# A change to a kernel

A Trainium2 kernel in raw Bass. Each change is traced through the code before it is run; then its result is given, and at the end why.

## The inputs

From the reference program:

~~~python
kernel_name = 'mk_conv_preact_d2_conv_nhwc1024_r4_ba72b6'
~~~

The reference program's inputs, by name, type and shape:

~~~text
x: float32 [8, 16, 16, 256]
L0_conv_w_qkv0: float32 [256, 768]
L0_conv_w_out0: float32 [256, 256]
L0_conv_w_qkv1: float32 [256, 768]
L0_conv_w_out1: float32 [256, 256]
L1_conv_Wq: float32 [256, 256]
L1_conv_bq: float32 [256]
L1_conv_Wk: float32 [256, 256]
L1_conv_bk: float32 [256]
L1_conv_Wv: float32 [256, 256]
L1_conv_bv: float32 [256]
L1_conv_Wo: float32 [256, 256]
L1_conv_bo: float32 [256]
L1_conv_sigma: float32 [1]
~~~

## The kernel

This version passes the check below. Parts that the changes do not touch are left out, as marked.

~~~python
import concourse.bass as bass
from concourse import mybir
from contextlib import ExitStack
FP32 = mybir.dt.float32
FP32R = mybir.dt.float32r
INT32 = mybir.dt.int32
ALU = mybir.AluOpType
ACT = mybir.ActivationFunctionType
AX = mybir.AxisListType
BATCHES, SIDE, DIM = 8, 16, 256
TOKENS = SIDE * SIDE
P = 128
TT = TOKENS // P
CC = DIM // P
# ... lines 15 to 35 left out
def build(nc, x, w_qkv0, w_out0, w_qkv1, w_out1, wq, bq, wk, bk, wv, bv, wo, bo, sigma, out):
    with ExitStack() as ctx:
        def sb(name, shape, dt=FP32):
            return ctx.enter_context(nc.sbuf_tensor(name, shape, dt))
        def sem(name):
            return ctx.enter_context(nc.semaphore(name))
# ... lines 42 to 92 left out
        rstd, nbias = [t[:, 0, :] for t in coef], [t[:, 1, :] for t in coef]
        xn = [sb(f"xn{k}", [P, CC, TOKENS]) for k in range(2)]
# ... lines 95 to 128 left out
        bank = [ctx.enter_context(nc.psum_tensor(f"bank{i}", [P, 512], FP32)) for i in range(8)]
# ... lines 130 to 140 left out
        t_late, vp_late, at_late = [wqkv_in[:, i // CC, i % CC, 0:2 * DIM].rearrange("p (c n) -> p c n", c=CC) for i in range(3)]
        proj_bank, q_bank = [bank[0], bank[2], bank[4], bank[5]], [bank[7], bank[0]]
        norm_bank = [bank[1], bank[6]]
        first_bank = [bank[0], bank[3]]
        fold_bank, values_fold_bank, first_q_bank = bank[7], bank[1], bank[7]
        xt_first = attn
        vp_banks, at_bank, pv_bank = [bank[6], bank[7]], bank[7], bank[1]
        x_loaded, x_half_loaded, stored = sem("x_loaded"), sem("x_half_loaded"), sem("stored")
        w_loaded = [sem(f"w_loaded{i}") for i in range(2)]
        qk_loaded, first_half_ready = sem("qk_loaded"), sem("first_half_ready")
        wout_loaded, l1_loaded, bias_loaded = sem("wout_loaded"), sem("l1_loaded"), sem("bias_loaded")
        iota_done, const_step, consts_ready = sem("iota_done"), sem("const_step"), sem("consts_ready")
        blank_ready = sem("blank_ready")
        head_ready = sem("head_ready")
        w_hi_done, w_split = sem("w_hi_done"), sem("w_split")
        fold_ready, fold_hi_done, fold_split = sem("fold_ready"), sem("fold_hi_done"), sem("fold_split")
        wot_ready, wot_done, bias_step = sem("wot_ready"), sem("wot_done"), sem("bias_step")
        r_split = sem("r_split")
        xt_ready = [sem(f"xt_ready{k}") for k in range(2)]
        norm_step = [sem(f"norm_step{k}") for k in range(2)]
        mv_cleared = sem("mv_cleared")
        var_ready = [sem(f"var_ready{k}") for k in range(2)]
# ... lines 163 to 168 stand in the diff
        kv_proj, kv_taken = sem("kv_proj"), sem("kv_taken")
        v_cleared, v_placed = sem("v_cleared"), [sem(f"v_placed{axis}") for axis in range(2)]
        q_proj, q_taken = sem("q_proj"), sem("q_taken")
        pe_waited = sem("pe_waited")
        kv_ready, o_ready = sem("kv_ready"), sem("o_ready")
        kv_masked, kv_masked_act = sem("kv_masked"), sem("kv_masked_act")
        o_even_done, o_done, ot_ready = sem("o_even_done"), sem("o_done"), sem("ot_ready")
        o_hi_done, o_lo_done = sem("o_hi_done"), sem("o_lo_done")
        y_ready, x1_ready, x1b_ready = sem("y_ready"), sem("x1_ready"), sem("x1b_ready")
        t_ready, t_hi_done, t_lo_done = sem("t_ready"), sem("t_hi_done"), sem("t_lo_done")
        row_done = sem("row_done")
        vp_ready, vp_hi_done, vp_lo_done = sem("vp_ready"), sem("vp_hi_done"), sem("vp_lo_done")
        s_ready, logits_done, max_ready = sem("s_ready"), sem("logits_done"), sem("max_ready")
        exp_done, sums_inverted = sem("exp_done"), sem("sums_inverted")
        soft_step, attn_ready = sem("soft_step"), sem("attn_ready")
        at_ready, at_hi_done, at_lo_done = sem("at_ready"), sem("at_hi_done"), sem("at_lo_done")
        pv_ready, out_ready = sem("pv_ready"), sem("out_ready")
        last_o_taken = sem("last_o_taken")
        late_t_taken, late_v_taken, late_at_taken = sem("late_t_taken"), sem("late_v_taken"), sem("late_at_taken")
        late_max, late_exp, late_inverse, half_stored = sem("late_max"), sem("late_exp"), sem("late_inverse"), sem("half_stored")
        x1_half, last_norm, last_hi, last_split = sem("x1_half"), sem("last_norm"), sem("last_hi"), sem("last_split")
        last_t_ready, last_t_taken, last_v_taken = sem("last_t_ready"), sem("last_t_taken"), sem("last_v_taken")
# ... lines 191 to 257 left out
        def _(pool):
# ... lines 259 to 261 left out
            def turn(b):
# ... lines 263 to 265 left out
                for c in range(CC):
                    pool.tensor_tensor(xt_lo[:, c, :].rearrange("p (w h) -> p w h", w=SIDE), by_axis(xn[0][:, c, :], 0),
# ... lines 268 to 285 left out
            def add_bias(b):
                pool.wait_ge(x1_ready, b + 1)
                pool.wait_ge(out_ready, b)
                for t in range(TT):
                    last = pool.tensor_tensor(x1b[:, t, :], x1[:, t, :], bias_out[:, :], ALU.add)
# ... lines 291 to 299 left out
            def weights(b):
                pool.wait_ge(sums_inverted, b + 1)
                pool.tensor_tensor(attn[:, :, :], exp_col[:, :, :], inv_sum[:, 1, :].unsqueeze(2).broadcast_to([P, TT, TOKENS]), ALU.mult)
                pool.tensor_tensor(row_weights[:, :, :], exp_row[:, :, :], inv_sum[:, 0, :].unsqueeze(2).broadcast_to([P, TT, P]),
                                   ALU.mult).then_inc(soft_step, 1)
                pool.wait_ge(soft_step, b + 1)
                for t in range(TT):
                    own = attn[:, t, t * P:(t + 1) * P]
                    last = pool.tensor_tensor(own, row_weights[:, t, :], own, ALU.add)
# ... lines 309 to 320 left out
            for t in range(TT):
                last = pool.tensor_tensor(x1b_last[:, t, :], x1[:, t, :], bias_out[:, :], ALU.add)
            last.then_inc(x1b_ready, 1)
            inverse_root(1, LAST)
            for t in range(TT):
                pool.wait_ge(late_inverse, t + 1)
                pool.tensor_tensor(attn[:, t, :], exp_col[:, t, :], inv_sum[:, 1, t:t + 1].broadcast_to([P, TOKENS]), ALU.mult)
                pool.tensor_tensor(row_weights[:, t, :], exp_row[:, t, :], inv_sum[:, 0, t:t + 1].broadcast_to([P, P]), ALU.mult
                                   ).then_inc(soft_step, 1)
                pool.wait_ge(soft_step, LAST + t)
                own = attn[:, t, t * P:(t + 1) * P]
                last = pool.tensor_tensor(own, row_weights[:, t, :], own, ALU.add)
            last.then_inc(attn_ready, 1)
        @block.scalar
        def _(act):
            act.dma_start(x_in[:, 1, :], x_dram[0, P:TOKENS, :]).then_inc(x_half_loaded, 16)
            act.dma_start(wl1[:, 1, :, :], wk.rearrange("(c p) n -> p c n", p=P)).then_inc(qk_loaded, 16)
            for axis, w in ((1, w_qkv1), (0, w_qkv0)):
                act.dma_start(wqkv_in[:, axis, 1, :], w[P:DIM, :]).then_inc(w_loaded[axis], 16)
            act.dma_start(wl1[:, 2, :, :], wv.rearrange("(c p) n -> p c n", p=P)).then_inc(l1_loaded, 16)
            act.dma_start(wout_in[:, 1, :, :], w_out1.rearrange("(c p) n -> p c n", p=P)).then_inc(wout_loaded, 16)
            def normalise(k, b):
                act.wait_ge(coef_ready[k], b + 1)
# ... lines 344 to 350 stand in the diff
            def take_kv(b, i):
                axis, t = tile_of(i)
                src = proj_bank[i]
                act.wait_ge(kv_proj, TILES * b + i + 1)
                act.activation(k_v[:, axis, t, :, :].rearrange("p i d -> p (i d)"), src[:, :], ACT.Copy).then_inc(kv_taken, 1)
            def place_rest(b):
                act.wait_ge(kv_taken, TILES * (b + 1))
                for s in range(BY_SYNC, SEQS):
                    tokens = slice(s * SIDE, (s + 1) * SIDE)
                    act.dma_start(v_wide[tokens, 0, :, s % NEAR, :], k_v[tokens, 0, :, 1, :]).then_inc(v_placed[0], 16)
            def take_q(b, i, scale=1.0, bank=None):
                act.wait_ge(q_proj, 2 * b + i + 1)
                act.activation(q[:, 1 - i, :, :].rearrange("p c n -> p (c n)"), (bank or q_bank[i])[:, :], ACT.Copy, scale=scale).then_inc(q_taken, 1)
            def mask_kv(b, axis):
                act.wait_ge(kv_ready, 2 * b + 2 - axis)
                for head in range(FOUR // HEAD):
                    own = slice(head % 2 * HEAD, (head % 2 + 1) * HEAD)
                    last = act.activation(kv[axis][:, 1, :, :, :, head // 2, own].rearrange("p t c s e -> p (t c s) e"),
                                          kv_bank[1][:, :].rearrange("p (a e) -> p a e", e=PAIR)[:, :, own], ACT.Copy,
                                          scale=head_scale[:, head:head + 1])
                last.then_inc(kv_masked_act, 1)
            def take_even(b, axis):
                act.wait_ge(o_ready, 2 * b + 2 - axis)
                for r in range(HALVES):
                    src = qkv_bank[r][:, :].rearrange("p (m s a) -> p m s a", m=TT * CC, s=2)
                    act.activation(o_even[:, r, :, :], src[:, :, 0, :], ACT.Copy, scale=parity[:, 0:1]).then_inc(o_even_done, 1)
            def split_o(b, axis, banks=ot_bank):
                act.wait_ge(ot_ready, 2 * b + 2 - axis)
                for c in range(CC):
                    last = act.activation(by_axis(o_hi[:, axis, c, :], axis),
                                          banks[1 - axis][:, c * TOKENS:(c + 1) * TOKENS].rearrange("p (s i) -> p s i", s=SIDE), ACT.Copy)
                last.then_inc(o_hi_done, 1)
            def exponentials(b, t):
                act.wait_ge(max_ready, b + 1)
                act.activation(exp_row[:, t, :], log_row[:, t, :], ACT.Exp, bias=neg_max[:, 0, t:t + 1],
                               accum_out=exp_sum[:, 0, t:t + 1])
                act.activation(exp_col[:, t, :], log_col[:, t, :], ACT.Exp, bias=neg_max[:, 1, t:t + 1],
                               accum_out=exp_sum[:, 1, t:t + 1]).then_inc(exp_done, 1)
            def split_attn(b, src=at_bank):
                act.wait_ge(at_ready, b + 1)
                act.activation(at_hi[:, :, :, :].rearrange("p j i q -> p (j i q)"), src[:, :], ACT.Copy).then_inc(at_hi_done, 1)
            def high_t(b):
                act.wait_ge(t_ready, b + 1)
                for c in range(CC):
                    last = act.activation(t_hi[:, c, :], t_bank[:, c * TOKENS:(c + 1) * TOKENS], ACT.Identity, bias=c1[:, c:c + 1])
                last.then_inc(t_hi_done, 1)
            def high_values(b, t):
# ... lines 398 to 405 stand in the diff
                take_even(b, 0)
                split_o(b, 1)
                take_kv(b + 1, 0)
                take_kv(b + 1, 1)
                split_o(b, 0)
                exponentials(b - 1, 0)
                exponentials(b - 1, 1)
                take_q(b + 1, 0)
            def project(b, far):
                if far:
                    normalise(0, b + 2)
                take_kv(b + 1, 2)
                take_kv(b + 1, 3)
                split_attn(b - 1)
                if not far:
                    place_rest(b + 1)
                take_q(b + 1, 1)
                normalise(1, b)
                mask_kv(b + 1, 1)
            def high_q(axis):
                act.wait_ge(w_loaded[axis], 32)
                act.activation(wqkv_hi[:, axis, :, 0:DIM], wqkv_in[:, axis, :, 0:DIM], ACT.Copy, scale=DIM ** -0.5)
            def high_kv(axis):
                act.activation(wqkv_hi[:, axis, :, DIM:3 * DIM], wqkv_in[:, axis, :, DIM:3 * DIM], ACT.Copy).then_inc(w_hi_done, 1)
            act.wait_ge(const_step, 1)
            act.activation(head_f[:, :], head_i[:, :], ACT.Copy).then_inc(head_ready, 1)
            def normalise_first():
                act.wait_ge(coef_ready[0], 1)
                act.activation(xn[0][:, 0, :], first_bank[0][:, 0:TOKENS], ACT.Identity,
                               bias=nbias[0][:, 0:1], scale=rstd[0][:, 0:1]).then_inc(xn_ready[0], 1)
            def place_first():
                act.wait_ge(v_cleared, 2)
                act.wait_ge(kv_taken, TT)
                for s in range(NEAR):
                    tokens = slice(s * SIDE, (s + 1) * SIDE)
                    act.dma_start(v_wide[tokens, 1, :, s % NEAR, :], k_v[tokens, 1, :, 1, :]).then_inc(v_placed[1], 16)
            def high_out():
                act.wait_ge(wout_loaded, 32)
                act.activation(wout_hi[:, :, :, :].rearrange("p a c n -> p (a c n)"),
                               wout_in[:, :, :, :].rearrange("p a c n -> p (a c n)"), ACT.Copy).then_inc(w_hi_done, 1)
            def high_fold(dst, step, src=y_bank):
                act.wait_ge(fold_ready, step)
                act.activation(dst[:, :, 0:DIM], src[:, :].rearrange("p (c n) -> p c n", c=CC), ACT.Copy).then_inc(fold_hi_done, 1)
# ... lines 449 to 458 left out
            take_kv(0, 3)
            act.wait_ge(kv_taken, TILES)
            for s in range(SEQS - FEW, SEQS):
                tokens = slice(s * SIDE, (s + 1) * SIDE)
                act.dma_start(v_wide[tokens, 0, :, s % NEAR, :], k_v[tokens, 0, :, 1, :]).then_inc(v_placed[0], 16)
            act.wait_ge(consts_ready, 2)
            take_q(0, 0, DIM ** -0.5, first_q_bank)
            mask_kv(0, 1)
            take_q(0, 1, DIM ** -0.5, first_q_bank)
            high_out()
            take_even(0, 1)
            mask_kv(0, 0)
            normalise(0, 1)
            take_even(0, 0)
            split_o(0, 1)
            take_kv(1, 0)
            take_q(1, 0)
            take_kv(1, 1)
            split_o(0, 0)
            take_kv(1, 2)
            normalise(0, 2)
            take_kv(1, 3)
            high_fold(wvo_hi, 3, values_fold_bank)
            mask_kv(1, 1)
            take_q(1, 1)
            normalise(1, 0)
            with act.Fori(1, LAST - 1) as b:
                attention(b)
                project(b, True)
            attention(LAST - 1)
            project(LAST - 1, False)
            take_even(LAST, 1)
            mask_kv(LAST, 0)
            split_o(LAST, 1, [bank[0], None])
            act.wait_ge(t_ready, LAST)
            for c in range(CC):
                last = act.activation(t_late[:, c, :], t_bank[:, c * TOKENS:(c + 1) * TOKENS], ACT.Identity, bias=c1[:, c:c + 1])
            last.then_inc(late_t_taken, 1)
            take_even(LAST, 0)
            act.wait_ge(ot_ready, 2 * BATCHES)
            act.activation(by_axis(o_last[:, 0, :], 0), bank[3][:, 0:TOKENS].rearrange("p (s i) -> p s i", s=SIDE), ACT.Copy
                           ).then_inc(last_o_taken, 1)
            for t in range(TT):
                act.wait_ge(vp_ready, TT * (LAST - 1) + t + 1)
                act.activation(vp_late[:, t, :], vp_banks[t][:, 0:DIM], ACT.Copy).then_inc(late_v_taken, 1)
            act.wait_ge(coef_ready[1], BATCHES)
            act.wait_ge(s_ready, TT * LAST)
            act.activation(xn[1][:, 0, :], last_x_bank[0][:, 0:TOKENS], ACT.Identity, bias=nbias[1][:, 0:1], scale=rstd[1][:, 0:1]
                           ).then_inc(last_norm, 1)
            act.wait_ge(last_norm, 1)
            act.activation(xn_hi[1][:, 0, :], xn[1][:, 0, :], ACT.Copy).then_inc(last_hi, 1)
# ... lines 510 to 540 left out
        def _(dve):
# ... lines 542 to 560 left out
            def statistics(k, b, banks=None):
                banks = banks or [norm_bank[k]] * CC
# ... lines 563 to 570 left out
                last.then_inc(norm_step[k], 1)
            def group_variance(k, b):
                dve.wait_ge(norm_step[k], STEPS * b + 2)
                dve.transpose(turned_mv[k][:, 0:2, :], mv[k][:, :, :]).then_inc(norm_step[k], 1)
                dve.wait_ge(norm_step[k], STEPS * b + 3)
                dve.tensor_reduce(group_sum[k][:, :], turned_mv[k][:, 0, :].rearrange("p (g i) -> p g i", g=GROUPS), AX.X, ALU.add
                                  ).then_inc(norm_step[k], 1)
                dve.wait_ge(norm_step[k], STEPS * b + 4)
                dve.scalar_tensor_tensor(off_mean[k][:, :].rearrange("p (g i) -> p g i", g=GROUPS),
                                         group_sum[k][:, :].unsqueeze(2).broadcast_to([P, GROUPS, GROUP]), 1.0 / GROUP,
                                         turned_mv[k][:, 0, :].rearrange("p (g i) -> p g i", g=GROUPS), ALU.mult, ALU.subtract
                                         ).then_inc(norm_step[k], 1)
                dve.wait_ge(norm_step[k], STEPS * b + 5)
                dve.tensor_tensor(turned_mv[k][:, 2, :], off_mean[k][:, :], off_mean[k][:, :], ALU.mult).then_inc(norm_step[k], 1)
                dve.wait_ge(norm_step[k], STEPS * b + 6)
                dve.tensor_reduce(square_sum[k][:, :], turned_mv[k][:, 1:3, :].rearrange("p s (g i) -> p g s i", g=GROUPS), AX.XY, ALU.add
                                  ).then_inc(norm_step[k], 1)
                dve.wait_ge(norm_step[k], STEPS * b + 7)
                dve.tensor_scalar(var_eps[k][:, :], square_sum[k][:, :], 1.0 / GROUP, EPS, ALU.mult, ALU.add).then_inc(var_ready[k], 1)
            def coefficients(k, b):
                dve.wait_ge(rstd_ready[k], b + 1)
                dve.scalar_tensor_tensor(rstd_nbias[k][:, 1, :], group_sum[k][:, :], -1.0 / GROUP, rstd_nbias[k][:, 0, :], ALU.mult, ALU.mult
                                         ).then_inc(norm_step[k], 1)
# ... lines 594 to 601 stand in the diff
            def mask_kv(b, axis):
                dve.wait_ge(kv_ready, 2 * b + 2 - axis)
                for pair in range(2):
                    last = dve.tensor_tensor(kv[axis][:, 0, :, :, :, pair, :].rearrange("p t c s e -> p (t c s) e"),
                                             kv_bank[0][:, :].rearrange("p (a e) -> p a e", e=PAIR),
                                             block_mask[:, pair * PAIR:(pair + 1) * PAIR].unsqueeze(1).broadcast_to([P, TT * CC * NEAR, PAIR]),
                                             ALU.mult)
                last.then_inc(kv_masked, 1)
            def take_odd(b, axis):
                for r in range(HALVES):
                    dve.wait_ge(o_even_done, 4 * b + 2 * (1 - axis) + r + 1)
                    src = qkv_bank[r][:, :].rearrange("p (m s a) -> p m s a", m=TT * CC, s=2)
                    last = dve.scalar_tensor_tensor(
                        o_tok[:, axis, :, :].rearrange("p t (c h a) -> p (t c) h a", c=CC, h=HALVES)[:, :, r, :],
                        src[:, :, 1, :], parity[:, 1:2], o_even[:, r, :, :], ALU.mult, ALU.add)
                last.then_inc(o_done, 1)
            def split_o(b, axis, banks=ot_bank):
                dve.wait_ge(o_hi_done, 2 * b + 2 - axis)
                for c in range(CC):
                    last = dve.tensor_tensor(by_axis(o_lo[:, axis, c, :], axis),
                                             banks[1 - axis][:, c * TOKENS:(c + 1) * TOKENS].rearrange("p (s i) -> p s i", s=SIDE),
                                             by_axis(o_hi[:, axis, c, :].bitcast(FP32), axis), ALU.subtract)
                last.then_inc(o_lo_done, 1)
            def logits(b, t, s_bank):
                dve.wait_ge(row_done, TT * (b + 1))
                dve.wait_ge(s_ready, TT * (b + 1))
                dve.scalar_tensor_tensor(log_row[:, t, :], s_bank[:, t * TOKENS + t * P:t * TOKENS + (t + 1) * P],
                                         row_term[:, t:t + 1], row_mask[:, :], ALU.add, ALU.add)
                dve.scalar_tensor_tensor(log_col[:, t, :], s_bank[:, t * TOKENS:(t + 1) * TOKENS],
                                         row_term[:, t:t + 1], col_mask[:, t, :], ALU.add, ALU.add).then_inc(logits_done, 1)
# ... lines 632 to 634 left out
                dve.tensor_reduce(neg_max[:, 1, :], log_col[:, :, :], AX.X, ALU.max, negate=True).then_inc(max_ready, 1)
            def split_attn(b, src=at_bank):
                dve.wait_ge(at_hi_done, b + 1)
                dve.tensor_tensor(at_lo[:, :, :, :].rearrange("p j i q -> p (j i q)"), src[:, :],
                                  at_hi[:, :, :, :].rearrange("p j i q -> p (j i q)").bitcast(FP32), ALU.subtract).then_inc(at_lo_done, 1)
            def final_sum(b, src=pv_bank):
                dve.wait_ge(pv_ready, TT * (b + 1))
                dve.wait_ge(x1b_ready, b + 1)
                dve.wait_ge(stored, 16 * b)
                dve.tensor_tensor(y_out[:, :, :].rearrange("p t d -> p (t d)"), src[:, :],
                                  x1b[:, :, :].rearrange("p t d -> p (t d)"), ALU.add).then_inc(out_ready, 1)
            def invert_sums(b):
                dve.wait_ge(exp_done, TT * (b + 1))
                dve.reciprocal(inv_sum[:, :, :], exp_sum[:, :, :]).then_inc(sums_inverted, 1)
            def low_t(b):
                dve.wait_ge(t_hi_done, b + 1)
                for c in range(CC):
                    last = dve.scalar_tensor_tensor(t_lo[:, c, :], t_bank[:, c * TOKENS:(c + 1) * TOKENS], c1[:, c:c + 1],
                                                    t_hi[:, c, :].bitcast(FP32), ALU.add, ALU.subtract)
                last.then_inc(t_lo_done, 1)
            def low_values(b, t):
                dve.wait_ge(vp_hi_done, TT * b + t + 1)
                dve.tensor_scalar(row_term[:, t:t + 1], vp_banks[t][:, DIM:DIM + 1], s0[:, :], None, ALU.add).then_inc(row_done, 1)
# ... lines 658 to 665 stand in the diff
                logits(b - 1, 0, y_bank)
                logits(b - 1, 1, y_bank)
                take_odd(b, 0)
                split_o(b, 1)
                maxima(b - 1)
                if far:
                    statistics(0, b + 2)
                split_o(b, 0)
                if far:
                    group_variance(0, b + 2)
            def add_residual(b):
                dve.wait_ge(y_ready, b + 1)
                dve.wait_ge(res_loaded, 16 * (b + 1))
                dve.wait_ge(x1b_ready, b)
                dve.tensor_tensor(x1[:, :, :].rearrange("p t d -> p (t d)"), y_bank[:, :],
                                  x_res[:, :, :].rearrange("p t d -> p (t d)"), ALU.add).then_inc(x1_ready, 1)
            def project(b, far):
                invert_sums(b - 1)
                add_residual(b)
                if far:
                    coefficients(0, b + 2)
                statistics(1, b)
# ... lines 688 to 693 stand in the diff
                if far:
                    dve.wait_ge(q_proj, 2 * (b + 1) + 1)
                    split_xn(0, b + 2)
            def low_qkv(axis):
                dve.wait_ge(w_hi_done, 2 - axis)
                dve.scalar_tensor_tensor(wqkv_lo[:, axis, :, 0:DIM], wqkv_in[:, axis, :, 0:DIM], DIM ** -0.5,
                                         wqkv_hi[:, axis, :, 0:DIM].bitcast(FP32), ALU.mult, ALU.subtract)
                dve.tensor_tensor(wqkv_lo[:, axis, :, DIM:3 * DIM], wqkv_in[:, axis, :, DIM:3 * DIM],
                                  wqkv_hi[:, axis, :, DIM:3 * DIM].bitcast(FP32), ALU.subtract).then_inc(w_split, 1)
            def low_out():
                dve.wait_ge(w_hi_done, 3)
                dve.tensor_tensor(wout_lo[:, :, :, :].rearrange("p a c n -> p (a c n)"), wout_in[:, :, :, :].rearrange("p a c n -> p (a c n)"),
                                  wout_hi[:, :, :, :].rearrange("p a c n -> p (a c n)").bitcast(FP32), ALU.subtract).then_inc(w_split, 1)
            def low_fold(lo, hi, step, src=y_bank):
                dve.wait_ge(fold_hi_done, step)
                dve.tensor_tensor(lo[:, :, 0:DIM], src[:, :].rearrange("p (c n) -> p c n", c=CC),
                                  hi[:, :, 0:DIM].bitcast(FP32), ALU.subtract).then_inc(fold_split, 1)
            def take_wo():
                dve.wait_ge(wot_ready, 1)
                dve.tensor_copy(wo_t[:, :, :].rearrange("p c n -> p (c n)"), y_bank[:, :]).then_inc(wot_done, 1)
            def take_columns():
                dve.wait_ge(fold_ready, 2)
# ... lines 716 to 718 left out
                dve.tensor_tensor(bias_out[:, :], fold_bank[:, 0:DIM], bo_row[:, :], ALU.add).then_inc(bias_step, 1)
# ... lines 720 to 725 left out
            def make_mask(i):
# ... lines 727 to 729 left out
                dve.tensor_tensor(dist, dist, dist, ALU.mult)
                const(dve.tensor_scalar(outside, ji[:, across, 0:width], same, -FAR, ALU.not_equal, ALU.mult))
                const(dve.scalar_tensor_tensor(mask, dist, neg_gw[:, :], outside, ALU.mult, ALU.add))
# ... lines 733 to 740 left out
            dve.tensor_scalar(parity[:, 0:1], parity[:, 1:2], -1.0, 1.0, ALU.mult, ALU.add).then_inc(consts_ready, 1)
            coefficients(0, 0)
            dve.wait_ge(coef_ready[0], 1)
            dve.tensor_scalar(xn[0][:, 1, :], first_bank[1][:, TOKENS:2 * TOKENS], rstd[0][:, 1:2], nbias[0][:, 1:2],
                              ALU.mult, ALU.add).then_inc(first_half_ready, 1)
            dve.wait_ge(first_half_ready, 1)
            dve.wait_ge(xn_ready[0], 1)
            for c in (1, 0):
                last = dve.tensor_copy(xt_first[:, c, :].rearrange("p (w h) -> p w h", w=SIDE), by_axis(xn[0][:, c, :], 0))
# ... lines 750 to 756 left out
            for c in range(CC):
                dve.tensor_scalar(bq_rep[:, c, :], scratch[:, 0, 0:P], bias_in[:, 0, c:c + 1], None, ALU.mult)
                last = dve.tensor_scalar(bv2_rep[:, c, :], scratch[:, 0, 0:P], bias_in[:, 2, c:c + 1], 2.0, ALU.mult, ALU.mult)
            last.then_inc(bias_step, 1)
            dve.wait_ge(bias_step, 2)
            const(dve.tensor_tensor(neg_gw[:, :], sig[:, :], sig[:, :], ALU.mult))
            const(dve.tensor_scalar(neg_gw[:, :], neg_gw[:, :], -2.0, None, ALU.mult))
            dve.reciprocal(neg_gw[:, :], neg_gw[:, :])
            for t in range(TT):
                last = dve.tensor_scalar(hcol[:, t:t + 1], pi[:, 1:2], float(t * SIDE // TT), None, ALU.add)
            const(last)
            masks = [(row_mask[:, :], P, 2, pi[:, 2:3], 1, pi[:, 1:2])]
            masks += [(col_mask[:, t, :], TOKENS, 1, hcol[:, t:t + 1], 2, pi[:, 2:3]) for t in range(TT)]
            make_mask(0)
            take_wo()
            make_mask(1)
            mask_kv(0, 1)
            statistics(0, 1)
            group_variance(0, 1)
            take_odd(0, 1)
            mask_kv(0, 0)
            coefficients(0, 1)
            split_xn(0, 1)
            take_odd(0, 0)
# ... lines 781 to 789 stand in the diff
            split_xn(0, 2)
            statistics(1, 0)
# ... lines 792 to 797 stand in the diff
            with dve.Fori(1, LAST - 1) as b:
                attention(b, True)
                project(b, True)
            attention(LAST - 1, False)
            project(LAST - 1, False)
            take_odd(LAST, 1)
            mask_kv(LAST, 0)
            split_o(LAST, 1, [bank[0], None])
            take_odd(LAST, 0)
            dve.wait_ge(ot_ready, 2 * BATCHES)
            dve.tensor_copy(by_axis(o_last[:, 1, :], 0), bank[4][:, TOKENS:2 * TOKENS].rearrange("p (s i) -> p s i", s=SIDE)
                            ).then_inc(last_o_taken, 1)
            def late_row_term(t):
                dve.wait_ge(late_v_taken, t + 1)
                dve.tensor_scalar(row_term[:, t:t + 1], vp_banks[t][:, DIM:DIM + 1], s0[:, :], None, ALU.add).then_inc(row_done, 1)
            def late_logits(t):
                dve.wait_ge(row_done, TT * (LAST - 1) + t + 1)
                dve.wait_ge(s_ready, TT * (LAST - 1) + t + 1)
                s_part = late_s_bank[t][:, t * TOKENS:(t + 1) * TOKENS]
                dve.scalar_tensor_tensor(log_row[:, t, :], s_part[:, t * P:(t + 1) * P], row_term[:, t:t + 1], row_mask[:, :], ALU.add, ALU.add)
                dve.scalar_tensor_tensor(log_col[:, t, :], s_part, row_term[:, t:t + 1], col_mask[:, t, :], ALU.add, ALU.add
                                         ).then_inc(logits_done, 1)
            def late_maxima(t):
                dve.wait_ge(logits_done, TT * (LAST - 1) + t + 1)
                dve.tensor_reduce(neg_max[:, 0, t:t + 1], log_row[:, t, :], AX.X, ALU.max, negate=True)
                dve.tensor_reduce(neg_max[:, 1, t:t + 1], log_col[:, t, :], AX.X, ALU.max, negate=True).then_inc(late_max, 1)
            def late_invert(t):
                dve.wait_ge(late_exp, t + 1)
                dve.reciprocal(inv_sum[:, :, t], exp_sum[:, :, t]).then_inc(late_inverse, 1)
            late_row_term(0)
            dve.wait_ge(y_ready, BATCHES)
            dve.wait_ge(res_loaded, 16 * BATCHES)
            dve.wait_ge(x1b_ready, LAST)
            for t, done in ((0, x1_half), (1, x1_ready)):
                dve.tensor_tensor(x1[:, t, :], last_y_bank[:, t * DIM:(t + 1) * DIM], x_res[:, t, :], ALU.add).then_inc(done, 1)
            statistics(1, LAST, last_x_bank)
# ... lines 834 to 840 stand in the diff
                              ALU.mult, ALU.add).then_inc(last_split, 1)
            dve.wait_ge(last_split, 1)
            dve.tensor_copy(xn_hi[1][:, 1, :], xn[1][:, 1, :]).then_inc(last_split, 1)
            dve.wait_ge(last_split, 2)
# ... lines 845 to 850 stand in the diff
            dve.wait_ge(last_t_ready, 2)
            dve.tensor_scalar(t_last[:, 1, :], last_t_bank[1][:, TOKENS:2 * TOKENS], c1[:, 1:2], None, ALU.add).then_inc(last_t_taken, 1)
            late_maxima(1)
            def last_logits_of(t):
                dve.wait_ge(last_v_taken, t + 1)
                dve.tensor_scalar(row_term[:, t:t + 1], vp_banks[t][:, DIM:DIM + 1], s0[:, :], None, ALU.add).then_inc(row_done, 1)
                dve.wait_ge(row_done, TT * LAST + t + 1)
                dve.wait_ge(s_ready, TT * LAST + t + 1)
                s_part = last_s_bank[t][:, 0:TOKENS]
                dve.scalar_tensor_tensor(log_row_last[:, t, :], s_part[:, t * P:(t + 1) * P], row_term[:, t:t + 1], row_mask[:, :],
                                         ALU.add, ALU.add).then_inc(last_logits, 1)
                dve.scalar_tensor_tensor(log_col_last[:, t, :], s_part, row_term[:, t:t + 1], col_mask[:, t, :],
                                         ALU.add, ALU.add).then_inc(last_logits, 1)
                dve.wait_ge(last_logits, 2 * t + 1)
                dve.tensor_reduce(neg_max_last[:, 0, t:t + 1], log_row_last[:, t, :], AX.X, ALU.max, negate=True)
                dve.wait_ge(last_logits, 2 * t + 2)
                dve.tensor_reduce(neg_max_last[:, 1, t:t + 1], log_col_last[:, t, :], AX.X, ALU.max, negate=True).then_inc(last_max, 1)
            last_logits_of(0)
            late_invert(1)
            last_logits_of(1)
            for t in range(TT):
                dve.wait_ge(last_exp, t + 1)
                dve.reciprocal(inv_sum_last[:, :, t], exp_sum_last[:, :, t]).then_inc(last_inverse, 1)
                dve.wait_ge(last_inverse, t + 1)
                dve.tensor_scalar(attn_last[:, t, :], exp_col_last[:, t, :], inv_sum_last[:, 1, t:t + 1], None, ALU.mult).then_inc(last_scaled, 1)
                dve.wait_ge(last_scaled, t + 1)
                own = attn_last[:, t, t * P:(t + 1) * P]
                dve.scalar_tensor_tensor(own, exp_row_last[:, t, :], inv_sum_last[:, 0, t:t + 1], own, ALU.mult, ALU.add
                                         ).then_inc(last_weights_ready, 1)
            def last_sum(t):
                dve.wait_ge(x1b_ready, BATCHES)
                dve.wait_ge(last_pv_ready, t + 1)
                dve.tensor_tensor(y_last[:, t, :], last_pv_bank[t][:, 0:DIM], x1b_last[:, t, :], ALU.add).then_inc(last_y_ready, 1)
# ... lines 884 to 887 left out
        def _(pe):
# ... lines 889 to 975 left out
            def project_t(b, halves=range(CC)):
                pe.wait_ge(xn_split[1], b + 1)
                for m in halves:
                    last = product(t_bank[:, m * TOKENS:(m + 1) * TOKENS],
                                   [((g_hi[:, c, m * P:(m + 1) * P], g_lo[:, c, m * P:(m + 1) * P]),
                                     (xn_hi[1][:, c, :], xn_lo[1][:, c, :])) for c in range(CC)])
                if CC - 1 in halves:
                    last.then_inc(t_ready, 1)
# ... lines 984 to 1013 left out
                last.then_inc(wot_ready, 1)
            def fold_columns(i, weight, vector):
                for m in range(CC):
                    for e in range(CC):
                        pe.matmul(fold_bank[:, DIM + 2 * i + m:DIM + 2 * i + m + 1], wl1[:, weight, e, m * P:(m + 1) * P],
                                  bias_in[:, vector, e:e + 1], start=(e == 0), stop=(e == CC - 1))
            def fold_scalar():
                for e in range(CC):
                    pe.matmul(fold_bank[:, DIM + 2 * CC:DIM + 2 * CC + 1], bq_rep[:, e, :], bias_in[:, 1, e:e + 1],
                              start=(e == 0), stop=(e == CC - 1))
            def fold_row():
                pe.wait_ge(wot_done, 1)
                for e in range(CC):
                    last = pe.matmul(fold_bank[:, 0:DIM], bv2_rep[:, e, :], wo_t[:, e, :], start=(e == 0), stop=(e == CC - 1))
                last.then_inc(fold_ready, 1)
            def fold_values(m):
                pe.wait_ge(xn_ready[0], 3)
                for e in range(CC):
                    last = pe.matmul(values_fold_bank[:, m * DIM:(m + 1) * DIM], wl1[:, 2, e, m * P:(m + 1) * P], wo_t[:, e, :],
                                     start=(e == 0), stop=(e == CC - 1))
                if m == CC - 1:
                    last.then_inc(fold_ready, 1)
            def transpose_x(b):
# ... lines 1037 to 1044 stand in the diff
                pe.wait_ge(vp_lo_done, TT * (b - 1) + 1)
                scores(b - 1, 0, y_bank)
                scores(b - 1, 1, y_bank)
                queries(b, 0)
                transpose_output(b, 1)
                if far:
                    transpose_x(b + 2)
                project_kv(b + 1, 0)
                project_kv(b + 1, 1)
                pe.wait_ge(o_lo_done, 2 * b + 1)
                transpose_output(b, 0)
                pe.wait_ge(vp_lo_done, TT * b)
                project_q(b + 1, 0)
                pe.wait_ge(logits_done, TT * b)
                project_out(b, 1)
                project_out(b, 0)
            def transpose_x1(b):
                pe.wait_ge(x1_ready, b + 1)
                transpose_tokens(x1, norm_bank[1]).then_inc(xt_ready[1], 1)
            def project(b, far):
                project_kv(b + 1, 2)
                transpose_x1(b)
                project_kv(b + 1, 3)
# ... lines 1068 to 1072 left out
                if far:
                    pe.wait_ge(xn_ready[0], b + 3)
# ... lines 1075 to 1091 left out
            def first_kv(i):
                axis, t = tile_of(i)
                x_first = xt_first if axis == 0 else xn[0]
                if i == 0:
                    pe.wait_ge(w_loaded[1], 32)
                    pe.wait_ge(xn_ready[0], 1)
# ... lines 1098 to 1103 left out
            def first_q(i):
                axis = 1 - i
                x_first = xt_first if axis == 0 else xn[0]
# ... lines 1107 to 1168 left out
            def plain_scores(t, t_plain, dst):
                for c in range(CC):
                    last = pe.matmul(dst, t_plain[:, c, t * P:(t + 1) * P], xn[1][:, c, :], start=(c == 0), stop=(c == CC - 1))
# ... lines 1172 to 1180 left out
            project_t(LAST - 1, [0])
            transpose_output(LAST, 1, [bank[0], None])
            project_t(LAST - 1, [1])
# ... lines 1184 to 1274 left out
~~~

## The check

Each version is built for the chip and then run in the instruction-level simulator with its race detector on. The run must end, and the outputs must be finite and agree with the reference within bounds. A version can fail by a data race, a semaphore race, a deadlock, NaN or inf, wrong values, a read of memory that it has not written, or a refusal by the build. The simulator fills memory that was never written with NaN and refuses most reads of bytes that still belong to an earlier tile.

## Change 1, to the kernel above

~~~diff
--- before.py
+++ after.py
@@ -163,6 +163,7 @@
         rstd_ready = [sem(f"rstd_ready{k}") for k in range(2)]
         coef_ready = [sem(f"coef_ready{k}") for k in range(2)]
         xn_ready = [sem(f"xn_ready{k}") for k in range(2)]
+        xn_second_half = sem("xn_second_half")
         xn_hi_done = [sem(f"xn_hi_done{k}") for k in range(2)]
         xn_split = [sem(f"xn_split{k}") for k in range(2)]
         res_loaded, turned = sem("res_loaded"), sem("turned")
@@ -344,7 +345,7 @@
                 act.wait_ge(xn_split[k], b - 1 if k == 0 else b)
                 if k == 0:
                     act.wait_ge(turned, b)
-                for c in range(CC):
+                for c in range(CC if k == 0 else 1):
                     last = act.activation(xn[k][:, c, :], norm_bank[k][:, c * TOKENS:(c + 1) * TOKENS], ACT.Identity,
                                           bias=nbias[k][:, c:c + 1], scale=rstd[k][:, c:c + 1])
                 last.then_inc(xn_ready[k], 1)
@@ -398,8 +399,8 @@
                 act.wait_ge(vp_ready, TT * b + t + 1)
                 act.activation(vp_hi[:, t, :], vp_banks[t][:, 0:DIM], ACT.Copy).then_inc(vp_hi_done, 1)
             def attention(b):
+                high_t(b - 1)
                 take_even(b, 1)
-                high_t(b - 1)
                 high_values(b - 1, 0)
                 mask_kv(b, 0)
                 high_values(b - 1, 1)
@@ -594,8 +595,14 @@
                 dve.wait_ge(norm_step[k], STEPS * b + STEPS)
                 dve.transpose(coef[k][:, :, :], rstd_nbias[k][:, :, :].unsqueeze(3).broadcast_to([P, 2, GROUPS, GROUP])
                               ).then_inc(coef_ready[k], 1)
+            def normalise_second_half(b):
+                dve.wait_ge(coef_ready[1], b + 1)
+                dve.tensor_scalar(xn[1][:, 1, :], norm_bank[1][:, TOKENS:2 * TOKENS], rstd[1][:, 1:2], nbias[1][:, 1:2],
+                                  ALU.mult, ALU.add).then_inc(xn_second_half, 1)
             def split_xn(k, b):
                 dve.wait_ge(xn_ready[k], b + 1)
+                if k == 1:
+                    dve.wait_ge(xn_second_half, b + 1)
                 dve.tensor_copy(xn_hi[k][:, :, :], xn[k][:, :, :]).then_inc(xn_hi_done[k], 1)
                 dve.wait_ge(xn_hi_done[k], b if k == 0 else b + 1)
                 dve.tensor_tensor(xn_lo[k][:, :, :], xn[k][:, :, :], xn_hi[k][:, :, :].bitcast(FP32), ALU.subtract).then_inc(xn_split[k], 1)
@@ -658,8 +665,8 @@
                 dve.tensor_tensor(vp_lo[:, t, :], vp_banks[t][:, 0:DIM], vp_hi[:, t, :].bitcast(FP32), ALU.subtract
                                   ).then_inc(vp_lo_done, 1)
             def attention(b, far):
+                low_t(b - 1)
                 take_odd(b, 1)
-                low_t(b - 1)
                 low_values(b - 1, 0)
                 mask_kv(b, 0)
                 low_values(b - 1, 1)
@@ -688,6 +695,7 @@
                 group_variance(1, b)
                 split_attn(b - 1)
                 coefficients(1, b)
+                normalise_second_half(b)
                 mask_kv(b + 1, 1)
                 split_xn(1, b)
                 final_sum(b - 1)
@@ -781,9 +789,9 @@
             take_columns()
             split_o(0, 1)
             low_out()
+            split_o(0, 0)
             statistics(0, 2)
             group_variance(0, 2)
-            split_o(0, 0)
             coefficients(0, 2)
             add_residual(0)
             dve.wait_ge(kv_proj, TILES + TT)
@@ -792,6 +800,7 @@
             group_variance(1, 0)
             make_mask(2)
             coefficients(1, 0)
+            normalise_second_half(0)
             low_values_weights()
             mask_kv(1, 1)
             split_xn(1, 0)
@@ -834,7 +843,6 @@
             group_variance(1, LAST)
             late_logits(0)
             coefficients(1, LAST)
-            late_maxima(0)
             dve.wait_ge(coef_ready[1], BATCHES)
             dve.wait_ge(s_ready, TT * LAST)
             dve.tensor_scalar(xn[1][:, 1, :], last_x_bank[1][:, TOKENS:2 * TOKENS], rstd[1][:, 1:2], nbias[1][:, 1:2],
@@ -845,6 +853,7 @@
             dve.tensor_tensor(xn_lo[1][:, 1, :], xn[1][:, 1, :], xn_hi[1][:, 1, :].bitcast(FP32), ALU.subtract).then_inc(last_split, 1)
             dve.wait_ge(last_hi, 1)
             dve.tensor_tensor(xn_lo[1][:, 0, :], xn[1][:, 0, :], xn_hi[1][:, 0, :].bitcast(FP32), ALU.subtract).then_inc(last_split, 1)
+            late_maxima(0)
             late_row_term(1)
             late_logits(1)
             late_invert(0)
@@ -1037,8 +1046,8 @@
                 pe.wait_ge(x_loaded, 16 * (b + 1))
                 transpose_tokens(x_in, norm_bank[0]).then_inc(xt_ready[0], 1)
             def attention(b, far):
+                project_t(b - 1)
                 queries(b, 1)
-                project_t(b - 1)
                 project_values(b - 1, 0)
                 key_value(b, 0)
                 project_values(b - 1, 1)
~~~

### Trace

1. The diff, in order.
- A new semaphore `xn_second_half`.
- ACT `normalise` loops over `CC if k == 0 else 1`: for k=1 only columns 0:256 of `norm_bank[1]`, into `xn[1][:, 0, :]`.
- ACT `attention`: `high_t` goes before `take_even`.
- DVE gains `normalise_second_half`: columns 256:512 of `norm_bank[1]` into `xn[1][:, 1, :]`. `split_xn` gains a wait for k=1.
- DVE `attention`: `low_t` goes before `take_odd`.
- Calls of the new function in `project(b)` and in the prologue.
- Prologue `split_o(0, 0)` goes before `statistics(0, 2)`.
- Tail `late_maxima(0)` goes after the last splits.
- PE `attention`: `project_t(b - 1)` goes before `queries(b, 1)`.

2. Semaphore counts. DVE calls the new function once for b=0, once per loop trip, and once for `LAST - 1`. The value after call b is b+1, and `split_xn(1, b)` waits `xn_second_half >= b + 1`: 1 at b=0, 2 at b=1, `LAST` at the end. `xn_ready[1]` still rises once per b, since `last` is defined after one trip. The tail uses `last_norm` and `last_split` instead, so no call is missing there.

3. Are all bytes of `xn[1]` written before `split_xn` reads them? Half 0 comes through `xn_ready[1]`, half 1 through the new wait. Both halves are covered, and the read-after-write on DVE itself has its semaphore.

4. Legality of the new `tensor_scalar`: one PSUM tensor input, two fp32 `[P, 1]` scalars, fp32 output in SBUF. The tail's second-half instruction has the same form. `rstd[1]` and `nbias[1]` come from the transpose that increments `coef_ready[1]`, and that is waited for.

5. Can PE overwrite bank 6 too soon? `vp_banks[0]` is also bank 6. `project_values(b - 1, 0)` follows `project_t(b - 1)`, which waits `xn_split[1] >= b`; that increment comes after both reads for b-1. This remains ordered.

6. Are the two reads of bank 6 ordered with each other? ACT, in `normalise(1, b)`, waits `coef_ready[1] >= b + 1` and `xn_split[1] >= b`, then reads `norm_bank[1][:, 0:256]`. DVE waits `coef_ready[1] >= b + 1`, then reads `norm_bank[1][:, 256:512]`. `norm_bank = [bank[1], bank[6]]`, so both touch the one 2 KiB bank over all 128 partitions. At b=0 both need value 1; `xn_split[1] >= 0` holds at once. At b=1 both need value 2, and `xn_split[1] >= 1` was met by the preceding split. At `LAST - 1` both need `LAST`. DVE does not wait on `xn_ready[1]` before its read, and ACT never waits on `xn_second_half`. The same transpose releases both, with no edge between them. Disjoint columns do not help: the Trainium skill's PSUM page says ScalarE and VectorE reads of one bank and quadrant collide, even read against read at disjoint columns.

7. Does other printed code separate such pairs? The first half-and-half normalisation uses `first_bank = [bank[0], bank[3]]`; `mask_kv` uses `kv_bank[1]` on ACT and `kv_bank[0]` on DVE; `take_odd` waits for `o_even_done` per bank; `low_t` waits `t_hi_done`. Each has separate banks or a semaphore. Before the change ACT alone read bank 6 for normalising in batches 0 to `LAST - 1`, and `statistics(1, b)` preceded it through `coef_ready`. The new pair has neither protection.

8. Might the reordering form a cycle? In the loop PE, ACT and DVE all move the t work forward together. `project_t(b - 1)` needs `xn_split[1] >= b`, already produced by DVE in the preceding `project`. No wait in `low_t` or `high_t` depends on `queries(b, 1)`. The bank behind `t_bank` stands in lines left out, so any lost protection there stays undecided.

9. Prologue `split_o(0, 0)` waits `o_hi_done >= 2`. ACT issues that split before `normalise(0, 2)`, so it does not need the later `coefficients(0, 2)`. Tail `late_maxima(0)` now follows `last_hi >= 1`; ACT issues `last_hi` before the omitted lines, and the printed steps up to it need no `late_max`. No cycle shows.

10. Weighing. The counts and data coverage close; omitted PE lines leave some room. The unordered ACT and DVE reads of bank 6 occur from b=0 and repeat in every later `project`. In the prologue ACT may lag through its queued work, but no semaphore enforces that. A bank conflict between the two engines is the forecast first failure.

Verdict before the run: it fails with a data race (chance of passing: 14 in 100).

### Result

The version failed with a data race.

~~~text
PsumBankConflict: PSUM bank conflict (core 0): Activation READ(bank6) and the earlier DVE READ(bank6) both use PSUM bank 6, partitions 0-31, and nothing orders them: the earlier instruction is DVE instruction #122 and engine Activation is only synchronized with DVE instructions through #121.
Prior Instruction I-808 : DVE TensorScalarPtr wait:S[coef_ready1]>=1 out=[dt.float32@xn1_set+256:[[512, 128], [1, 256]]] in=[dt.float32@bank6_set+256:[[512, 128], [1, 256]], dt.float32@coef1_set+1:[[64, 128], [1, 1]], dt.float32@coef1_set+33:[[64, 128], [1, 1]]] op0=AluOpType.mult reverse0=False op1=AluOpType.add reverse1=False apply_transpose=False is_tensor_scalar_addr=False is_scalar_tensor_tensor=False is_tensor_tensor_scan=False negate_second_output=False  update:S[xn_second_half]++1
Current Instruction I-383 : ACT Activation wait:S[xn_split1]>=0 out=[dt.float32@xn1_set:[[512, 128], [1, 256]]] in=[dt.float32@bank6_set:[[512, 128], [1, 256]], dt.float32@coef1_set+32:[[64, 128], [1, 1]], dt.float32@coef1_set:[[64, 128], [1, 1]], 0] func=ActivationFunctionType.Identity  update:S[xn_ready1]++1
~~~

## Trying a fix

Step 6 found this: I-808, the DVE half read, and I-383, the ACT half read, share bank 6, partitions 0-31. ACT knows DVE only through #121, the transpose; the read is #122. `normalise` must wait for `xn_second_half`; that adds no wait to DVE.

~~~diff
--- before.py
+++ after.py
@@ -346,4 +346,6 @@
                 if k == 0:
                     act.wait_ge(turned, b)
+                if k == 1:
+                    act.wait_ge(xn_second_half, b + 1)
                 for c in range(CC if k == 0 else 1):
                     last = act.activation(xn[k][:, c, :], norm_bank[k][:, c * TOKENS:(c + 1) * TOKENS], ACT.Identity,
~~~

Call b raises `xn_second_half` to b + 1 after its read of bank 6, so the ACT read follows it. DVE issues that call directly after `coefficients(1, b)`, which ACT already awaits, so no new cycle arises; `split_xn` orders successive increments. The main risk is a second fault: `project_t` now precedes `queries(b, 1)` and may have lost a wait protecting `t_bank`, whose bank stands in left-out lines. A pass remains likelier. Chance of passing: 72 in 100.

The patched version passed the check.

The pass confirms that one wait on `xn_second_half` orders the two reads of bank 6. It cures the fault in the simulator's terms; the patched version was not run on a chip. It gives up the overlap of the two halves: ACT starts its half only after DVE's. The moved t work passed with it, but no run tested those three hunks alone; the loss of a wait on `t_bank` was a guess at left-out lines.

## Why change 1 failed

The rule goes by bank and partitions, not by bytes: two engines on one PSUM bank and quadrant need an order, read against read included. It comes from the message and the Trainium skill's PSUM page. Before the change ACT alone normalised from this bank in batches 0 to `LAST - 1`, after the `statistics` reads.

On a chip the skill says two such reads that overlap raise `PSUM_COLLISION` and mostly return wrong data, so harm is possible whenever the two meet in time.

The trace in hindsight. The forecast was right, and step 6 decided it. Recounted, the waits of step 2 hold: 1 at b=0, 2 at b=1, `LAST` at `LAST - 1`. Step 8 left open the bank behind `t_bank`, which stands in left-out lines, and step 9 leaned on left-out PE lines of the prologue and the tail. The first run stopped at the bank conflict and did not settle the reordered t work or the moved `split_o(0, 0)` and `late_maxima(0)`. The patched version keeps all of these moves and passed, so the check found no second fault in them.

To carry over. When two engines access the same 32-partition quadrant of one PSUM bank, reads included, look for a chain of semaphores, direct or through another engine, that puts one access after the other; a common producer and disjoint columns do not order them.
